# A change to a kernel

A Trainium2 kernel in raw Bass. Each change is traced through the code before it is run; then its result is given, and at the end why.

## The inputs

From the reference program:

~~~python
kernel_name = 'mk_conv_seq_d2_conv_nchw512_r4_376f6e'
~~~

The reference program's inputs, by name, type and shape:

~~~text
x: float32 [16, 128, 16, 16]
L0_conv_text_emb: float32 [192]
L0_conv_density_w: float32 [128]
L0_conv_density_b: float32 []
L0_conv_sparse_w: float32 [64, 128]
L0_conv_sparse_b: float32 [64]
L0_conv_text_w: float32 [64, 192]
L0_conv_text_b: float32 [64]
L0_conv_out_w: float32 [128, 64]
L0_conv_out_b: float32 [128]
L1_conv_Wq: float32 [16, 128]
L1_conv_bq: float32 [16]
L1_conv_Wk: float32 [16, 128]
L1_conv_bk: float32 [16]
L1_conv_Wv: float32 [128, 128]
L1_conv_bv: float32 [128]
L1_conv_gamma: float32 [1]
~~~

## The kernel

This version passes the check below. Lines that stand in the diff are not repeated here, as marked.

~~~python
from contextlib import ExitStack
import concourse.bass as bass
from concourse import mybir
from concourse.alu_op_type import AluOpType as ALU
ACT = mybir.ActivationFunctionType
AX = mybir.AxisListType
F32 = mybir.dt.float32
BF16 = mybir.dt.bfloat16
U32 = mybir.dt.uint32
TOPK = 25
# ... lines 11 to 17 stand in the diff
              ("text_wT", 2 * E), ("emb", 2)]
    at, columns = 0, {}
    for name, width in widths:
        columns[name] = slice(at, at + width)
        at += width
    return columns, at
def sparse_fusion_attention(nc, x, params, E, T, D, out):
    B, C, H, W = x.shape
    HW = H * W
    QUAD = 32
    GB = 128 // QUAD
# ... lines 29 to 55 stand in the diff
        fused = sb("fused", [128, B, HW])
        par = sb("par", [128, PAR_COLS])
        density_w_col, density_b_col = block_of("density_w", C), block_of("density_b", 128)
        gamma_col, bv_col, out_b_col = block_of("gamma", C), block_of("bv", C), block_of("out_b", C)
        bqk_col = block_of("bqk", 128)
        wvT_raw, wqkT, outwT = block_of("wvT", C), block_of("wqkT", C), block_of("outwT", E)
        sparse_rows = block_of("sparse_w", E)
        sparse_b_col, text_b_col = block_of("sparse_b", E), block_of("text_b", E)
        text_wT, emb_cols = block_of("text_wT", T // 2), block_of("emb", T // 2)
# ... lines 65 to 75 stand in the diff
        top8 = sb("top8", [128, 8])
# ... lines 77 to 111 stand in the diff
        keys_ready = sem("keys_ready")
        topk_step = sem("topk_step")
        mask_ready = sem("mask_ready")
        fused_done = sem("fused_done")
        fused_ready = sem("fused_ready")
        bcast_done = sem("bcast_done")
# ... lines 118 to 135 stand in the diff
        rsum_ready = sem("rsum_ready")
        att_ready = sem("att_ready")
        back_done = sem("back_done")
        res_ready = sem("res_ready")
        stored = sem("stored")
        block = ctx.enter_context(nc.Block())
        @block.sync
        def _(sp):
            sp.dma_start(par[:, 0:PAR_EARLY], params[:, 0:PAR_EARLY]).then_inc(par_in[0], 16)
# ... lines 145 to 265 stand in the diff
            def chain(ins):
                steps[0] += 1
# ... lines 268 to 302 stand in the diff
                                  SIGMOID_IS_ONE, ALU.add, ALU.min).then_inc(keys_ready, 1)
            def keys_from_below(h):
                dve.wait_ge(keys_ready, h + 1)
                chain(dve.tensor_scalar(key_a[:, h], key_b[:, h], SIGMOID_IS_ZERO, None, ALU.max))
            def top_k_round(h, r):
                keys, free = (key_a, key_b) if r % 2 == 0 else (key_b, key_a)
                chain(dve.max(top8[:], keys[:, h]))
                chain(dve.match_replace(out=free[:, h], in_to_replace=top8[:], in_values=keys[:, h],
                                        imm_value=TAKEN))
            def top_k_last(h):
                chain(dve.max(top8[:], key_b[:, h]))
                chain(dve.tensor_copy(last8[:, 0:TOPK % 8], top8[:, 0:TOPK % 8]))
                chain(dve.match_replace(out=key_a[:, h], in_to_replace=last8[:], in_values=key_b[:, h],
# ... lines 316 to 321 stand in the diff
            for r in range(3):
# ... lines 323 to 377 stand in the diff
                for j in range(GB):
                    if j % PB == 0:
                        pe.wait_ge(x_in[(GB * g + j) // PB], 16)
                    last = pe.matmul(bank[LOGITS_BANK[g // 2]][QUAD * j:QUAD * (j + 1), 0:HW],
                                     dens_w[:, g % 2, :], tok[:, GB * g + j, :],
                                     start=g % 2 == 0, stop=g % 2 == 1)
                if g % 2 == 1:
                    last.then_inc(logits_done, 1)
# ... lines 386 to 402 stand in the diff
            last.then_inc(text_done, 1)
            pe.wait_ge(fuse_ready, 1)
# ... lines 405 to 561 stand in the diff
           L1_conv_bk, L1_conv_Wv, L1_conv_bv, L1_conv_gamma):
    import numpy as _np
    import concourse.bacc as _bacc
    from concourse import mybir as _mybir
    from concourse.bass_utils import run_bass_kernel_spmd as _run
    C, E, T, D = x.shape[1], L0_conv_sparse_w.shape[0], L0_conv_text_w.shape[1], L1_conv_Wq.shape[0]
    columns, width = parameter_columns(C, E, T, D)
    params = _np.zeros((128, width), _np.float32)
    a = _np.asarray
    params[:, columns["density_w"]] = a(L0_conv_density_w)[:, None]
    params[:, columns["density_b"]] = a(L0_conv_density_b)
    params[:, columns["gamma"]] = a(L1_conv_gamma)[0]
    params[:, columns["bv"]] = a(L1_conv_bv)[:, None]
    params[:, columns["out_b"]] = a(L0_conv_out_b)[:, None]
    for row in range(0, 128, 2 * D):
        params[row:row + 2 * D:2, columns["bqk"]] = a(L1_conv_bq)[:, None]
        params[row + 1:row + 2 * D:2, columns["bqk"]] = a(L1_conv_bk)[:, None]
    params[:, columns["wvT"]] = a(L1_conv_Wv).T
    first = columns["wqkT"].start
    params[:, first:first + 2 * D:2] = a(L1_conv_Wq).T
    params[:, first + 1:first + 2 * D:2] = a(L1_conv_Wk).T
    params[0:E, columns["outwT"]] = a(L0_conv_out_w).T
    params[0:E, columns["sparse_w"]] = a(L0_conv_sparse_w)
    params[0:E, columns["sparse_b"]] = a(L0_conv_sparse_b)[:, None]
    params[0:E, columns["text_b"]] = a(L0_conv_text_b)[:, None]
    for t in range(2):
        first = columns["text_wT"].start + E * t
        params[0:T // 2, first:first + E] = a(L0_conv_text_w)[:, T // 2 * t:T // 2 * (t + 1)].T
        params[0:T // 2, columns["emb"].start + t] = a(L0_conv_text_emb)[T // 2 * t:T // 2 * (t + 1)]
    nc = _bacc.Bacc("TRN2", target_bir_lowering=False, num_devices=1)
    arrays = {"in_x_dram": _np.ascontiguousarray(x), "in_params_dram": params}
    ins = [nc.dram_tensor(name, v.shape, _mybir.dt.from_np(v.dtype), kind="ExternalInput").ap()
           for name, v in arrays.items()]
    outs = [nc.dram_tensor(f"out_{i}_dram", shape, _mybir.dt.from_np(_np.dtype(dtype)), kind="ExternalOutput").ap()
            for i, (shape, dtype) in enumerate(_OUTS)]
    sparse_fusion_attention(nc, *ins, E, T, D, *outs)
    r = _run(nc, [arrays], core_ids=[0])
    got = tuple(r.results[0][f"out_{i}_dram"] for i in range(len(_OUTS)))
    return got[0]
~~~

## The check

Each version is built for the chip and then run in the instruction-level simulator with its race detector on. The run must end, and the outputs must be finite and agree with the reference within bounds. A version can fail by a data race, a semaphore race, a deadlock, NaN or inf, wrong values, a read of memory that it has not written, or a refusal by the build. The simulator fills memory that was never written with NaN and refuses most reads of bytes that still belong to an earlier tile.

## Change 1, to the kernel above

~~~diff
--- before.py
+++ after.py
@@ -11,7 +11,6 @@
 SIGMOID_IS_ONE = 16.635532
 SIGMOID_IS_ZERO = -88.72284
 TAKEN = -3.0e38
-KEY_COPIES = [3, 2, 1]
 def parameter_columns(C, E, T, D):
     widths = [("density_w", 1), ("density_b", 1), ("gamma", 1), ("bv", 1), ("out_b", 1), ("bqk", 1),
               ("wvT", C), ("wqkT", 2 * D), ("outwT", C), ("sparse_w", C), ("sparse_b", 1), ("text_b", 1),
@@ -29,27 +28,34 @@
     G = B // GB
     PB = 2
     NP = B // PB
+    HP = NP // 2
     JC = HW // 128
-    NS = sum(KEY_COPIES)
-    KP = NS * D
-    STACK_DMAS = 2 * len(KEY_COPIES)
-    STACK_LOADS = [[0, 1], [2, 3]]
     HB = B // 2
     VC = C + 1
-    assert C == 128 and 2 * D == QUAD and B == G * GB and KP + QUAD == 128
+    assert C == 128 and 2 * D == QUAD and B == G * GB
     COLS, PAR_COLS = parameter_columns(C, E, T, D)
     PAR_EARLY = COLS["outwT"].start
-    parts_dram = nc.dram_tensor("parts_dram", (3, D, 2, B, HW), BF16, kind="Internal").ap()
-    part_write = parts_dram.rearrange("t d s b n -> t b (d s) n")
-    part_read = parts_dram.rearrange("t d s b n -> s (t d) (b n)")
     x_view = x.rearrange("b c h w -> c b (h w)")
     out_view = out.rearrange("b c h w -> c b (h w)")
+    def q_set(p):
+        return 2 * (p // HP) + p % 2
+    def first_group(p):
+        return 2 * (p % HP // 2)
+    def set_images(s):
+        p = HP * (s // 2) + s % 2
+        return [PB * p, PB * p + 1, PB * (p + 2), PB * (p + 2) + 1]
     with ExitStack() as ctx:
         def sb(name, shape, dt=F32):
             return ctx.enter_context(nc.sbuf_tensor(name, shape, dt))
         def sem(name):
             return ctx.enter_context(nc.semaphore(name))
-        bank = [ctx.enter_context(nc.psum_tensor(f"bank{i}", [128, 512], F32)) for i in range(8)]
+        bank0 = ctx.enter_context(nc.psum_tensor("bank0", [128, 512], F32))
+        s_bank = ctx.enter_context(nc.psum_tensor("s_bank", [128, PB, 512], F32))
+        t_bank = ctx.enter_context(nc.psum_tensor("t_bank", [128, PB, 512], F32))
+        o_bank = ctx.enter_context(nc.psum_tensor("o_bank", [128, PB, 512], F32))
+        bank7 = ctx.enter_context(nc.psum_tensor("bank7", [128, 512], F32))
+        bank = [bank0[:], s_bank[:, 0], s_bank[:, 1], t_bank[:, 0], t_bank[:, 1],
+                o_bank[:, 0], o_bank[:, 1], bank7[:]]
         def block_of(name, rows):
             return par[0:rows, COLS[name]]
         tok = sb("tok", [128, B, HW])
@@ -65,11 +71,19 @@
         wvT = sb("wvT", [C, C])
         gbv = sb("gbv", [C, 1])
         fuseT = sb("fuseT", [C, C])
+        e_bias = sb("e_bias", [E, 1])
         e_sum = sb("e_sum", [E, 1])
         c_col = sb("c_col", [C, 1])
         table_loader = sb("table_loader", [C, 1])
         dens_w = sb("dens_w", [C, 2, QUAD])
-        ident = sb("ident", [128, 128])
+        wq_even = sb("wq_even", [C, QUAD])
+        wk_even = sb("wk_even", [C, QUAD])
+        even_row = sb("even_row", [128, 1])
+        bq_even = sb("bq_even", [128, 1])
+        bk_even = sb("bk_even", [128, 1])
+        ident = sb("ident", [128, 129])
+        ident16 = sb("ident16", [128, 128], BF16)
+        ones16 = sb("ones16", [128, 128], BF16)
         idle_input = sb("idle_input", [128, 512], BF16)
         key_a = sb("key_a", [128, 2, HW])
         key_b = sb("key_b", [128, 2, HW])
@@ -77,35 +91,37 @@
         last8 = sb("last8", [128, 8])
         mask = sb("mask", [128, 2, HW], BF16)
         sel = sb("sel", [128, HB, 128], BF16)
-        rem1 = sb("rem1", [128, 2, HW])
-        parts = sb("parts", [128, G, 3, HW], BF16)
-        q_stack = sb("q_stack", [128, B, HW], BF16)
-        k_stack = sb("k_stack", [128, B, HW], BF16)
+        q_rows = sb("q_rows", [128, G, HW])
+        k_rows = sb("k_rows", [128, G, HW])
         val = sb("val", [128, B, JC, VC])
-        neg_max = sb("neg_max", [128, 2, JC, QUAD], BF16)
-        ident16 = sb("ident16", [128, 128], BF16)
-        ew = sb("ew", [128, 2, JC, HW])
-        rsum = sb("rsum", [128, 2, JC])
-        att = sb("att", [128, 2, JC, C])
+        neg_max = sb("neg_max", [128, 2, JC, 128], BF16)
+        neg_row = sb("neg_row", [128, 2, HW], BF16)
+        ew = sb("ew", [128, 2, PB, JC, HW])
+        rsum = sb("rsum", [128, 2, PB, JC])
+        att = sb("att", [128, 2, PB, JC, C])
         LOGITS_BANK = [0, 7]
-        MASK_BANK = [3, 4, 0, 3, 3, 4, 1, 2]
-        PART_ORDER = [(0, 0), (1, 0), (0, 1), (2, 0), (1, 1), (2, 1)]
+        MASK_BANK = [3, 4, 5, 6]
+        VAL_BANK = [0, 7, 0, 7, 0, 7, 3, 4]
         IDLE_PRODUCTS = 8
         x_in = [sem(f"x_in{i}") for i in range(NP)]
         par_in = [sem("par_in0"), sem("par_in1")]
         idle_ready = sem("idle_ready")
-        dens_w_zero = sem("dens_w_zero")
+        dve_const = sem("dve_const")
         dens_w_ready = sem("dens_w_ready")
+        qk_w_ready = sem("qk_w_ready")
+        bias_done = sem("bias_done")
+        bias_ready = sem("bias_ready")
         ident_zero = sem("ident_zero")
         ident_ready = sem("ident_ready")
+        ident16_ready = sem("ident16_ready")
         sel_zero = sem("sel_zero")
         const_ready = sem("const_ready")
-        shift_const = sem("shift_const")
         wvT_ready = sem("wvT_ready")
         fuse_done = sem("fuse_done")
         fuse_ready = sem("fuse_ready")
         text_done = sem("text_done")
         text_ready = sem("text_ready")
+        e_bias_ready = sem("e_bias_ready")
         c_done = sem("c_done")
         c_ready = sem("c_ready")
         logits_done = sem("logits_done")
@@ -118,18 +134,12 @@
         tok_ready = sem("tok_ready")
         qk_done = sem("qk_done")
         qk_ready = sem("qk_ready")
-        p0_ready = sem("p0_ready")
-        r1_ready = sem("r1_ready")
-        p1_ready = sem("p1_ready")
-        p2_ready = sem("p2_ready")
-        parts_out = [sem(f"parts_out{n}") for n in range(len(STACK_LOADS))]
-        stack_in = [sem(f"stack_in{n}") for n in range(len(STACK_LOADS))]
         val_done = sem("val_done")
         val_ready = sem("val_ready")
         s_done = sem("s_done")
         max_ready = sem("max_ready")
-        shift_done = sem("shift_done")
-        shift_ready = sem("shift_ready")
+        row_done = sem("row_done")
+        row_ready = sem("row_ready")
         st_done = sem("st_done")
         ew_ready = sem("ew_ready")
         att_done = sem("att_done")
@@ -145,121 +155,97 @@
             for i in range(NP):
                 sp.dma_start(tok[:, PB * i:PB * (i + 1), :],
                              x_view[:, PB * i:PB * (i + 1), :]).then_inc(x_in[i], 16)
-                if i == 0:
+                if i == 1:
                     sp.dma_start(par[:, PAR_EARLY:], params[:, PAR_EARLY:]).then_inc(par_in[1], 16)
-            for n, groups in enumerate(STACK_LOADS):
-                for t, k in PART_ORDER:
-                    g = groups[k]
-                    sp.wait_ge((p0_ready, p1_ready, p2_ready)[t], g + 1)
-                    sp.dma_start(part_write[t, GB * g:GB * (g + 1)], parts[:, g, t, :]
-                                 ).then_inc(parts_out[n], 16)
-                sp.wait_ge(parts_out[n], 16 * 3 * len(groups))
-                lo, hi = GB * groups[0], GB * (groups[-1] + 1)
-                queries, keys = part_read[0, :, HW * lo:HW * hi], part_read[1, :, HW * lo:HW * hi]
-                for part, copies in enumerate(KEY_COPIES):
-                    first = D * sum(KEY_COPIES[:part])
-                    rows = slice(first, first + D * copies)
-                    sp.dma_start(q_stack[rows, lo:hi, :], queries[0:D * copies]).then_inc(stack_in[n], 16)
-                    sp.dma_start(k_stack[rows, lo:hi, :],
-                                 keys[D * part:D * (part + 1)].unsqueeze(0).to_broadcast(
-                                     [copies, D, HW * (hi - lo)])).then_inc(stack_in[n], 16)
-            def store(b):
-                sp.wait_ge(res_ready, b + 1)
+            for p in range(NP - 1):
+                sp.wait_ge(res_ready, p + 1)
+                sp.dma_start(out_view[:, PB * p:PB * (p + 1), :],
+                             tok[:, PB * p:PB * (p + 1), :]).then_inc(stored, 16)
+            for i in range(PB):
+                b = PB * (NP - 1) + i
+                sp.wait_ge(res_ready, NP + i)
                 sp.dma_start(out_view[:, b, :], tok[:, b, :]).then_inc(stored, 16)
-            with sp.Fori(0, B - 2) as b:
-                store(b)
-            store(B - 2)
-            store(B - 1)
-            sp.wait_ge(stored, 16 * B)
+            sp.wait_ge(stored, 16 * (NP - 1 + PB))
         @block.gpsimd
         def _(pool):
+            pool.memset(ident[:], 0.0).then_inc(ident_zero, 1)
+            pool.wait_ge(ident_zero, 1)
+            pool.affine_select(out=ident[:], in_=ident[:], compare_op=ALU.not_equal, fill=1.0, base=0,
+                               pattern=[[-1, 129]], channel_multiplier=1).then_inc(ident_ready, 1)
             pool.memset(sel[:], 0.0).then_inc(sel_zero, 1)
             pool.wait_ge(sel_zero, 1)
             sel_view = sel[:].rearrange("p (g j) n -> p g j n", j=GB)
             pool.affine_select(out=sel_view, in_=sel_view, compare_op=ALU.not_equal, fill=1.0, base=0,
                                pattern=[[-1, 2], [-QUAD, GB], [0, 128]], channel_multiplier=1)
-            pool.memset(val[:, :, :, C:VC], 1.0).then_inc(const_ready, 1)
-            pool.memset(ident[:], 0.0).then_inc(ident_zero, 1)
-            pool.wait_ge(ident_zero, 1)
-            pool.affine_select(out=ident[:], in_=ident[:], compare_op=ALU.not_equal, fill=1.0, base=0,
-                               pattern=[[-1, 128]], channel_multiplier=1).then_inc(ident_ready, 1)
+            pool.memset(val[:, :, :, C:VC], 1.0)
+            pool.memset(ones16[:], 1.0)
+            pool.memset(neg_max[:], 0.0).then_inc(const_ready, 1)
             pool.wait_ge(ident_ready, 1)
-            pool.tensor_copy(ident16[:], ident[:]).then_inc(shift_const, 1)
-            pool.wait_ge(shift_const, 1)
-            pool.memset(neg_max[:], 0.0).then_inc(shift_const, 1)
-            pool.wait_ge(shift_const, 2)
-            pool.memset(k_stack[KP:128], 1.0).then_inc(shift_const, 1)
-            pool.wait_ge(shift_const, 3)
-            for g in range(G):
-                pool.wait_ge(p1_ready, g + 1)
-                pool.tensor_tensor(parts[:, g, 2, :], rem1[:, g % 2, :], parts[:, g, 1, :], ALU.subtract
-                                   ).then_inc(p2_ready, 1)
+            pool.tensor_copy(ident16[:], ident[:, 0:128]).then_inc(ident16_ready, 1)
         @block.scalar
         def _(act):
             act.wait_ge(par_in[0], 16)
             act.activation(table_loader[:], gamma_col, ACT.Exp)
+            act.wait_ge(fuse_done, 1)
+            act.copy(fuseT[:], bank[6][:, 0:C]).then_inc(fuse_ready, 1)
+            act.wait_ge(e_bias_ready, 1)
+            act.wait_ge(text_done, 1)
+            act.activation(e_sum[:], bank[5][0:E, 0:1], ACT.Identity, bias=e_bias[:]).then_inc(text_ready, 1)
             act.wait_ge(c_done, 1)
             act.activation(c_col[:], bank[5][:, 0:1], ACT.Identity, bias=out_b_col).then_inc(c_ready, 1)
             act.wait_ge(c_ready, 1)
             def fused_out(i):
                 act.wait_ge(fused_done, i + 1)
                 act.activation(fused[:, PB * i:PB * (i + 1), :],
-                               bank[1 + i % 2][:].rearrange("p (b n) -> p b n", b=PB),
+                               bank[1 + i % 2].rearrange("p (b n) -> p b n", b=PB),
                                ACT.Identity, bias=c_col[:]).then_inc(fused_ready, 1)
-            def first_part(g):
-                act.wait_ge(qk_done, g + 1)
-                act.activation(parts[:, g, 0, :], bank[5 + g % 2][:, 0:HW], ACT.Identity, bias=bqk_col
-                               ).then_inc(p0_ready, 1)
-            def second_part(g):
-                act.wait_ge(r1_ready, g + 1)
-                act.copy(parts[:, g, 1, :], rem1[:, g % 2, :]).then_inc(p1_ready, 1)
+            def qk_out(s):
+                if s == 0:
+                    act.wait_ge(bias_ready, 1)
+                act.wait_ge(qk_done, s + 1)
+                act.activation(q_rows[:, s, :], bank[5 + s % 2][:, 0:HW], ACT.Identity, bias=bq_even[:])
+                act.activation(k_rows[:, s, :], bank[5 + s % 2][:, HW:2 * HW], ACT.Identity, bias=bk_even[:]
+                               ).then_inc(qk_ready, 1)
             def val_out(i):
+                if i == 0:
+                    act.wait_ge(const_ready, 1)
                 act.wait_ge(val_done, i + 1)
                 act.copy(val[:, PB * i:PB * (i + 1), :, 0:C],
-                         bank[7 * (1 - i % 2)][:].rearrange("p (b j n) -> p b j n", b=PB, j=JC)
+                         bank[VAL_BANK[i]].rearrange("p (b j n) -> p b j n", b=PB, j=JC)
                          ).then_inc(val_ready, 1)
-            for i in range(4):
+            def row_out(p):
+                rows = slice(QUAD * first_group(p), QUAD * (first_group(p) + PB))
+                act.wait_ge(row_done, p + 1)
+                act.copy(neg_row[rows, p % 2, :], bank[0][rows, 0:HW]).then_inc(row_ready, 1)
+            def exp_step(p, i):
+                act.wait_ge(st_done, PB * p + i + 1)
+                if p >= 2:
+                    act.wait_ge(att_done, PB * (p - 2) + i + 1)
+                act.activation(ew[:, p % 2, i], t_bank[:, i].rearrange("p (j n) -> p j n", j=JC), ACT.Exp
+                               ).then_inc(ew_ready, 1)
+            for i in range(6):
                 fused_out(i)
-            first_part(0)
-            fused_out(4)
-            second_part(0)
-            first_part(1)
-            fused_out(5)
-            second_part(1)
+            val_out(0)
+            qk_out(0)
+            qk_out(1)
             fused_out(6)
             fused_out(7)
-            act.wait_ge(const_ready, 1)
-            for i in range(NP // 2):
+            for i in range(1, 6):
                 val_out(i)
-            first_part(2)
-            second_part(2)
-            val_out(4)
-            first_part(3)
-            second_part(3)
-            val_out(5)
-            def exp_step(b, s, reused):
-                act.wait_ge(st_done, b + 1)
-                if reused:
-                    act.wait_ge(att_done, b - 1)
-                act.activation(ew[:, s], bank[3 + s][:].rearrange("p (j n) -> p j n", j=JC), ACT.Exp
-                               ).then_inc(ew_ready, 1)
-            def shift_out(b, s):
-                act.wait_ge(shift_done, b + 1)
-                act.copy(q_stack[KP:128, b, :], bank[1 + s][KP:128, 0:HW]).then_inc(shift_ready, 1)
-            shift_out(0, 0)
+            qk_out(2)
+            qk_out(3)
             val_out(6)
-            shift_out(1, 1)
-            exp_step(0, 0, False)
-            exp_step(1, 1, False)
-            shift_out(2, 0)
+            row_out(0)
             val_out(7)
-            with act.Fori(1, B // 2 - 1) as i:
-                for s in range(2):
-                    shift_out(2 * i + s + 1, 1 - s)
-                    exp_step(2 * i + s, s, True)
-            shift_out(B - 1, 1)
-            exp_step(B - 2, 0, True)
-            exp_step(B - 1, 1, True)
+            row_out(1)
+            row_out(2)
+            for i in range(PB):
+                exp_step(0, i)
+            for p in range(1, NP):
+                for i in range(PB):
+                    exp_step(p, i)
+                if p + 2 < NP:
+                    row_out(p + 2)
         @block.vector
         def _(dve):
             steps = [0]
@@ -268,35 +254,37 @@
                 ins.then_inc(topk_step, 1)
                 dve.wait_ge(topk_step, steps[0])
             dve.memset(idle_input[:], 0.0).then_inc(idle_ready, 1)
-            dve.memset(dens_w[:], 0.0).then_inc(dens_w_zero, 1)
+            dve.memset(wq_even[:], 0.0)
+            dve.memset(wk_even[:], 0.0)
             dve.memset(last8[:], TAKEN)
-            dve.wait_ge(dens_w_zero, 1)
+            dve.memset(dens_w[:], 0.0).then_inc(dve_const, 1)
+            dve.wait_ge(dve_const, 1)
             dve.wait_ge(par_in[0], 16)
             for g in range(2):
                 last = dve.tensor_copy(dens_w[:, g, g:g + 1], density_w_col)
             last.then_inc(dens_w_ready, 1)
+            qk_pairs = wqkT.rearrange("c (d s) -> c d s", s=2)
+            dve.tensor_copy(wq_even[:].rearrange("c (d s) -> c d s", s=2)[:, :, 0], qk_pairs[:, :, 0])
+            dve.tensor_copy(wk_even[:].rearrange("c (d s) -> c d s", s=2)[:, :, 0], qk_pairs[:, :, 1]
+                            ).then_inc(qk_w_ready, 1)
             dve.tensor_scalar(wvT[:], wvT_raw, gamma_col, None, ALU.mult)
             dve.tensor_tensor(gbv[:], bv_col, gamma_col, ALU.mult).then_inc(wvT_ready, 1)
+            dve.wait_ge(ident_ready, 1)
+            dve.tensor_reduce(even_row[:], ident[:, 0:128].rearrange("p (d s) -> p d s", s=2)[:, :, 0],
+                              axis=AX.X, op=ALU.add).then_inc(dve_const, 1)
             dve.wait_ge(par_in[1], 16)
-            dve.wait_ge(fuse_done, 1)
-            dve.tensor_copy(fuseT[:], bank[6][:, 0:C]).then_inc(fuse_ready, 1)
-            dve.wait_ge(text_done, 1)
-            dve.tensor_scalar(e_sum[:], bank[5][0:E, 0:1], sparse_b_col, text_b_col, ALU.add, ALU.add
-                              ).then_inc(text_ready, 1)
+            dve.tensor_tensor(e_bias[:], sparse_b_col, text_b_col, ALU.add).then_inc(e_bias_ready, 1)
+            dve.wait_ge(dve_const, 2)
+            dve.tensor_tensor(bq_even[:], bqk_col, even_row[:], ALU.mult)
+            dve.wait_ge(bias_done, 1)
+            dve.tensor_tensor(bk_even[:], bank[6][:, 0:1], even_row[:], ALU.mult).then_inc(bias_ready, 1)
             def token_step(i):
                 pair = slice(PB * i, PB * (i + 1))
                 dve.wait_ge(fused_ready, i + 1)
                 dve.wait_ge(bcast_done, i + 1)
                 dve.copy_predicated(tok[:, pair, :],
-                                    bank[MASK_BANK[i]][:].rearrange("p (b n) -> p b n", b=PB).bitcast(U32),
+                                    bank[MASK_BANK[i % HP]].rearrange("p (b n) -> p b n", b=PB).bitcast(U32),
                                     fused[:, pair, :]).then_inc(tok_ready, 1)
-            def remainder(g):
-                dve.wait_ge(p0_ready, g + 1)
-                if g >= 2:
-                    dve.wait_ge(p2_ready, g - 1)
-                dve.scalar_tensor_tensor(out=rem1[:, g % 2, :], in0=bank[5 + g % 2][:, 0:HW],
-                                         scalar=bqk_col, in1=parts[:, g, 0, :],
-                                         op0=ALU.add, op1=ALU.subtract).then_inc(r1_ready, 1)
             def keys_out(h):
                 dve.wait_ge(logits_done, h + 1)
                 dve.tensor_scalar(key_b[:, h], bank[LOGITS_BANK[h]][:, 0:HW], density_b_col,
@@ -316,6 +304,15 @@
                                         imm_value=TAKEN))
                 dve.tensor_scalar(mask[:, h], key_a[:, h], TAKEN, None, ALU.is_equal
                                   ).then_inc(mask_ready, 1)
+            def max_step(p):
+                r = first_group(p)
+                dve.wait_ge(s_done, p + 1)
+                if p >= 2:
+                    dve.wait_ge(row_done, p - 1)
+                cols = neg_max[:, p % 2].rearrange("p c (r z) -> p r c z", z=QUAD)
+                dve.tensor_reduce(cols[:, r:r + PB, :, 0],
+                                  s_bank[:].rearrange("p i (c n) -> p i c n", c=JC),
+                                  axis=AX.X, op=ALU.max, negate=True).then_inc(max_ready, 1)
             assert TOPK // 8 == 3
             keys_out(0)
             keys_from_below(0)
@@ -323,55 +320,49 @@
                 top_k_round(0, r)
             top_k_last(0)
             keys_out(1)
-            for i in range(NP // 2):
+            for i in range(HP):
                 token_step(i)
-            remainder(0)
             keys_from_below(1)
-            top_k_round(1, 0)
-            remainder(1)
-            top_k_round(1, 1)
-            top_k_round(1, 2)
+            for r in range(3):
+                top_k_round(1, r)
             top_k_last(1)
-            for i in range(NP // 2, NP):
+            for i in range(HP, NP):
                 token_step(i)
-            remainder(2)
-            remainder(3)
-            def max_step(b, s):
-                dve.wait_ge(s_done, b + 1)
-                dve.tensor_reduce(neg_max[:, s, :, 0], bank[1 + s][:].rearrange("p (c n) -> p c n", c=JC),
-                                  axis=AX.X, op=ALU.max, negate=True).then_inc(max_ready, 1)
-            def norm_step(b, s):
-                o = bank[5 + s][:].rearrange("p (c n) -> p c n", c=JC)
-                dve.wait_ge(att_done, b + 1)
-                dve.reciprocal(rsum[:, s, :], o[:, :, C]).then_inc(rsum_ready, 1)
-                dve.wait_ge(rsum_ready, b + 1)
-                dve.tensor_tensor(att[:, s], o[:, :, 0:C],
-                                  rsum[:, s, :].unsqueeze(2).to_broadcast([128, JC, C]),
+            dve.wait_ge(const_ready, 1)
+            for p in range(3):
+                max_step(p)
+            o_all = o_bank[:].rearrange("p i (c n) -> p i c n", c=JC)
+            def norm_step(p, images, n):
+                dve.wait_ge(att_done, PB * p + images.stop)
+                if p >= 2:
+                    dve.wait_ge(back_done, p - 1)
+                dve.reciprocal(rsum[:, p % 2, images, :], o_all[:, images, :, C]).then_inc(rsum_ready, 1)
+                dve.wait_ge(rsum_ready, n)
+                k = images.stop - images.start
+                dve.tensor_tensor(att[:, p % 2, images], o_all[:, images, :, 0:C],
+                                  rsum[:, p % 2, images, :].unsqueeze(3).to_broadcast([128, k, JC, C]),
                                   ALU.mult).then_inc(att_ready, 1)
-            def result_step(b, s):
-                dve.wait_ge(back_done, b + 1)
-                dve.scalar_tensor_tensor(out=tok[:, b, :], in0=bank[7 * (1 - s)][:, 0:HW],
-                                         scalar=gbv[:], in1=tok[:, b, :],
+            def result_step(p, images, n):
+                dve.wait_ge(back_done, n)
+                at = tok[:, PB * p + images.start:PB * p + images.stop, :]
+                dve.scalar_tensor_tensor(out=at,
+                                         in0=bank[7].rearrange("p (b n) -> p b n", b=PB)[:, images, :],
+                                         scalar=gbv[:], in1=at,
                                          op0=ALU.add, op1=ALU.add).then_inc(res_ready, 1)
+            both = slice(0, PB)
             dve.wait_ge(wvT_ready, 1)
-            dve.wait_ge(shift_const, 3)
-            for b in range(4):
-                max_step(b, b % 2)
-            norm_step(0, 0)
-            max_step(4, 0)
-            norm_step(1, 1)
-            result_step(0, 0)
-            with dve.Fori(1, B // 2 - 2) as i:
-                for s in range(2):
-                    max_step(2 * i + s + 3, 1 - s)
-                    norm_step(2 * i + s, s)
-                    result_step(2 * i + s - 1, 1 - s)
-            for b in range(B - 4, B):
-                if b + 3 < B:
-                    max_step(b + 3, (b + 3) % 2)
-                norm_step(b, b % 2)
-                result_step(b - 1, (b - 1) % 2)
-            result_step(B - 1, (B - 1) % 2)
+            for p in range(NP - 1):
+                if p + 3 < NP:
+                    max_step(p + 3)
+                norm_step(p, both, p + 1)
+                if p >= 1:
+                    result_step(p - 1, both, p)
+            for i in range(PB):
+                norm_step(NP - 1, slice(i, i + 1), NP + i)
+                if i == 0:
+                    result_step(NP - 2, both, NP - 1)
+            for i in range(PB):
+                result_step(NP - 1, slice(i, i + 1), NP + i)
         @block.tensor
         def _(pe):
             def density(g):
@@ -386,17 +377,17 @@
             def fuse(i):
                 if i >= 2:
                     pe.wait_ge(fused_ready, i - 1)
-                pe.matmul(bank[1 + i % 2][:], fuseT[:],
+                pe.matmul(bank[1 + i % 2], fuseT[:],
                           tok[:, PB * i:PB * (i + 1), :].rearrange("p b n -> p (b n)"),
                           start=True, stop=True).then_inc(fused_done, 1)
             pe.wait_ge(idle_ready, 1)
             for _ in range(IDLE_PRODUCTS):
-                pe.matmul(bank[3][:], idle_input[:, 0:128], idle_input[:], start=True, stop=True)
+                pe.matmul(bank[3], idle_input[:, 0:128], idle_input[:], start=True, stop=True)
             pe.wait_ge(dens_w_ready, 1)
             density(0)
+            density(1)
             pe.wait_ge(par_in[1], 16)
             pe.matmul(bank[6][:, 0:C], sparse_rows, outwT, start=True, stop=True).then_inc(fuse_done, 1)
-            density(1)
             for t in range(2):
                 last = pe.matmul(bank[5][0:E, 0:1], text_wT[:, E * t:E * (t + 1)], emb_cols[:, t:t + 1],
                                  start=t == 0, stop=t == 1)
@@ -405,157 +396,175 @@
             fuse(0)
             pe.wait_ge(text_ready, 1)
             pe.matmul(bank[5][:, 0:1], outwT, e_sum[:], start=True, stop=True).then_inc(c_done, 1)
+            density(2)
             fuse(1)
-            density(2)
             density(3)
+            pe.wait_ge(ident_ready, 1)
+            pe.matmul(bank[6][:, 0:1], ident[:, 1:129], bqk_col, start=True, stop=True).then_inc(bias_done, 1)
             fuse(2)
             fuse(3)
             def broadcast(i):
-                if i == 2:
-                    pe.wait_ge(keys_ready, 1)
-                if i == 3:
-                    pe.wait_ge(tok_ready, 1)
-                if i == 4:
-                    pe.wait_ge(tok_ready, 4)
-                if i == 6:
-                    pe.wait_ge(fused_ready, NP)
+                if i == HP - 2:
+                    pe.wait_ge(c_ready, 1)
+                if i == HP - 1:
+                    pe.wait_ge(bias_ready, 1)
+                if i >= HP:
+                    pe.wait_ge(tok_ready, i - HP + 1)
+                if i >= HP + 2:
+                    pe.wait_ge(qk_ready, i - HP - 1)
                 for b in range(PB * i, PB * (i + 1)):
-                    last = pe.matmul(bank[MASK_BANK[i]][:, HW * (b % PB):HW * (b % PB + 1)],
+                    last = pe.matmul(bank[MASK_BANK[i % HP]][:, HW * (b % PB):HW * (b % PB + 1)],
                                      sel[:, b % HB, :], mask[:, b // HB], start=True, stop=True)
                 last.then_inc(bcast_done, 1)
-            def project(g):
-                if g == 0:
-                    pe.wait_ge(c_ready, 1)
-                if g >= 2:
-                    pe.wait_ge(r1_ready, g - 1)
-                for j in range(GB):
-                    if j % PB == 0:
-                        pe.wait_ge(tok_ready, (GB * g + j) // PB + 1)
-                    last = pe.matmul(bank[5 + g % 2][QUAD * j:QUAD * (j + 1), 0:HW], wqkT,
-                                     tok[:, GB * g + j, :], start=True, stop=True)
+            def project(s):
+                images = set_images(s)
+                if s == 0:
+                    pe.wait_ge(qk_w_ready, 1)
+                pe.wait_ge(tok_ready, images[-1] // PB + 1)
+                for n, weights in enumerate((wq_even, wk_even)):
+                    for j, b in enumerate(images):
+                        last = pe.matmul(bank[5 + s % 2][QUAD * j:QUAD * (j + 1), HW * n:HW * (n + 1)],
+                                         weights[:], tok[:, b, :], start=True, stop=True)
                 last.then_inc(qk_done, 1)
             def values(i):
                 if i == 0:
+                    pe.wait_ge(keys_ready, 1)
+                    pe.wait_ge(wvT_ready, 1)
+                if i == 1:
                     pe.wait_ge(keys_ready, 2)
-                    pe.wait_ge(wvT_ready, 1)
-                if i >= 2:
+                if 2 <= i < HP + 2:
                     pe.wait_ge(val_ready, i - 1)
+                pe.wait_ge(tok_ready, max(i, VAL_BANK[i] + 2 if i >= HP + 2 else 0) + 1)
                 for c in range(PB * JC):
-                    last = pe.matmul(bank[7 * (1 - i % 2)][:, 128 * c:128 * (c + 1)],
+                    last = pe.matmul(bank[VAL_BANK[i]][:, 128 * c:128 * (c + 1)],
                                      tok[:, PB * i + c // JC, 128 * (c % JC):128 * (c % JC + 1)],
                                      wvT[:], start=True, stop=True)
                 last.then_inc(val_done, 1)
+            def group(p, i):
+                r = QUAD * (first_group(p) + i)
+                return slice(r, r + QUAD)
+            def scores(p, c):
+                for i in range(PB):
+                    rows, s = group(p, i), q_set(p)
+                    last = pe.matmul(s_bank[:, i, HW * c:HW * (c + 1)],
+                                     q_rows[rows, s, 128 * c:128 * (c + 1)], k_rows[rows, s, :],
+                                     start=True, stop=True)
+                if c == JC - 1:
+                    last.then_inc(s_done, 1)
+            def scores_free(p):
+                if p == 0:
+                    pe.wait_ge(fused_ready, NP)
+                if p > 0:
+                    pe.wait_ge(max_ready, p)
+                pe.wait_ge(qk_ready, q_set(p) + 1)
+            def shift_rows(p):
+                pe.wait_ge(max_ready, p + 1)
+                if p == 0:
+                    pe.wait_ge(ident16_ready, 1)
+                    pe.wait_ge(val_ready, HP + 1)
+                if p > 0:
+                    pe.wait_ge(row_ready, p)
+                for c in range(JC):
+                    last = pe.matmul(bank[0][:, 128 * c:128 * (c + 1)], neg_max[:, p % 2, c, :], ident16[:],
+                                     start=True, stop=True)
+                last.then_inc(row_done, 1)
+            def scores_shift(p):
+                pe.wait_ge(row_ready, p + 1)
+                if p == 0:
+                    pe.wait_ge(val_ready, NP)
+                if p > 0:
+                    pe.wait_ge(ew_ready, PB * p)
+                for i in range(PB):
+                    rows = group(p, i)
+                    pe.matmul(t_bank[:, i, :], ones16[rows, :],
+                              neg_row[rows, p % 2, :].unsqueeze(1).to_broadcast([QUAD, JC, HW]),
+                              start=True, stop=False)
+            def scores_transposed(p, c):
+                for i in range(PB):
+                    rows, s = group(p, i), q_set(p)
+                    last = pe.matmul(t_bank[:, i, HW * c:HW * (c + 1)],
+                                     k_rows[rows, s, 128 * c:128 * (c + 1)], q_rows[rows, s, :],
+                                     start=False, stop=c == JC - 1)
+                    if c == JC - 1:
+                        last.then_inc(st_done, 1)
+            def attend(p):
+                for i in range(PB):
+                    pe.wait_ge(ew_ready, PB * p + i + 1)
+                    if p > 0:
+                        pe.wait_ge(att_ready, p)
+                    for c in range(JC):
+                        for j in range(JC):
+                            last = pe.matmul(o_bank[:, i, HW * c:HW * c + VC],
+                                             ew[:, p % 2, i, j, 128 * c:128 * (c + 1)],
+                                             val[:, PB * p + i, j, :],
+                                             start=j == 0, stop=j == JC - 1)
+                    last.then_inc(att_done, 1)
+            def back(p, images):
+                if p > 0:
+                    pe.wait_ge(res_ready, p)
+                for i in images:
+                    for c in range(JC):
+                        last = pe.transpose(bank[7][:, HW * i + 128 * c:HW * i + 128 * (c + 1)],
+                                            att[:, p % 2, i, c, :], ident[:, 0:128])
+                last.then_inc(back_done, 1)
             pe.wait_ge(const_ready, 1)
             pe.wait_ge(mask_ready, 1)
-            broadcast(0)
-            broadcast(1)
-            broadcast(2)
+            for i in range(HP):
+                broadcast(i)
             fuse(4)
+            fuse(5)
+            values(0)
             project(0)
-            broadcast(3)
             project(1)
-            fuse(5)
             fuse(6)
             fuse(7)
-            values(0)
-            values(1)
-            values(2)
+            for i in range(1, HP):
+                values(i)
+            scores_free(0)
+            for c in range(JC):
+                scores(0, c)
             pe.wait_ge(mask_ready, 2)
-            for i in range(NP // 2, NP):
+            for i in range(HP, NP):
                 broadcast(i)
-            values(3)
+            values(4)
+            values(5)
             project(2)
-            values(4)
             project(3)
-            values(5)
-            def scores(b, s):
+            scores_free(1)
+            for c in range(JC):
+                scores(1, c)
+            values(6)
+            shift_rows(0)
+            values(7)
+            shift_rows(1)
+            scores_free(2)
+            for c in range(JC):
+                scores(2, c)
+            scores_shift(0)
+            for c in range(JC):
+                scores_transposed(0, c)
+            shift_rows(2)
+            for p in range(NP):
+                if p + 1 < NP:
+                    scores_shift(p + 1)
+                if p + 3 < NP:
+                    scores_free(p + 3)
                 for c in range(JC):
-                    last = pe.matmul(bank[1 + s][:, HW * c:HW * (c + 1)],
-                                     q_stack[0:KP, b, 128 * c:128 * (c + 1)], k_stack[0:KP, b, :],
-                                     start=True, stop=True)
-                last.then_inc(s_done, 1)
-            def shift(b, s):
-                pe.wait_ge(max_ready, b + 1)
-                for c in range(JC):
-                    last = pe.matmul(bank[1 + s][KP:128, 128 * c:128 * (c + 1)], neg_max[:, s, c, :],
-                                     ident16[:], start=True, stop=True)
-                last.then_inc(shift_done, 1)
-            def scores_transposed(b, s, reused):
-                pe.wait_ge(shift_ready, b + 1)
-                if reused:
-                    pe.wait_ge(ew_ready, b - 1)
-                for c in range(JC):
-                    last = pe.matmul(bank[3 + s][:, HW * c:HW * (c + 1)],
-                                     k_stack[:, b, 128 * c:128 * (c + 1)], q_stack[:, b, :],
-                                     start=True, stop=True)
-                last.then_inc(st_done, 1)
-            def attend(b, s, reused):
-                pe.wait_ge(ew_ready, b + 1)
-                if reused:
-                    pe.wait_ge(att_ready, b - 1)
-                for c in range(JC):
-                    for j in range(JC):
-                        last = pe.matmul(bank[5 + s][:, HW * c:HW * c + VC],
-                                         ew[:, s, j, 128 * c:128 * (c + 1)], val[:, b, j, :],
-                                         start=j == 0, stop=j == JC - 1)
-                last.then_inc(att_done, 1)
-            def back(b, s, reused):
-                pe.wait_ge(att_ready, b + 1)
-                if reused:
-                    pe.wait_ge(res_ready, b - 1)
-                for c in range(JC):
-                    last = pe.transpose(bank[7 * (1 - s)][:, 128 * c:128 * (c + 1)], att[:, s, c, :],
-                                        ident[:])
-                last.then_inc(back_done, 1)
-            def step(b, s):
-                scores_transposed(b + 1, 1 - s, True)
-                scores(b + 3, 1 - s)
-                shift(b + 2, s)
-                attend(b, s, True)
-                back(b - 1, 1 - s, True)
-            pe.wait_ge(stack_in[0], 16 * STACK_DMAS)
-            pe.wait_ge(tok_ready, NP)
-            pe.wait_ge(shift_const, 3)
-            scores(0, 0)
-            scores(1, 1)
-            values(6)
-            shift(0, 0)
-            values(7)
-            shift(1, 1)
-            pe.wait_ge(shift_ready, 1)
-            scores(2, 0)
-            scores_transposed(0, 0, False)
-            scores_transposed(1, 1, False)
-            scores(3, 1)
-            shift(2, 0)
-            pe.wait_ge(r1_ready, G)
-            pe.wait_ge(val_ready, NP - 2)
-            attend(0, 0, False)
-            scores_transposed(2, 0, True)
-            scores(4, 0)
-            shift(3, 1)
-            attend(1, 1, False)
-            pe.wait_ge(val_ready, NP)
-            pe.wait_ge(ident_ready, 1)
-            back(0, 0, False)
-            with pe.Fori(1, HB // 2 - 2) as i:
-                step(2 * i, 0)
-                step(2 * i + 1, 1)
-            step(HB - 4, 0)
-            pe.wait_ge(stack_in[1], 16 * STACK_DMAS)
-            step(HB - 3, 1)
-            with pe.Fori(HB // 2 - 1, B // 2 - 2) as i:
-                step(2 * i, 0)
-                step(2 * i + 1, 1)
-            step(B - 4, 0)
-            for b in range(B - 3, B):
-                if b + 1 < B:
-                    scores_transposed(b + 1, (b + 1) % 2, True)
-                if b + 2 < B:
-                    shift(b + 2, b % 2)
-                attend(b, b % 2, True)
-                back(b - 1, (b - 1) % 2, True)
-            back(B - 1, 1, True)
+                    if p + 1 < NP:
+                        scores_transposed(p + 1, c)
+                    if p + 3 < NP:
+                        scores(p + 3, c)
+                if p < NP - 1:
+                    attend(p)
+                if p >= 1:
+                    pe.wait_ge(att_ready, p)
+                    back(p - 1, range(PB))
+                if p + 3 < NP:
+                    shift_rows(p + 3)
+            attend(NP - 1)
+            for i in range(PB):
+                pe.wait_ge(att_ready, NP + i)
+                back(NP - 1, range(i, i + 1))
 _OUTS = [((16, 128, 16, 16), 'float32')]
 def kernel(x, L0_conv_text_emb, L0_conv_density_w, L0_conv_density_b, L0_conv_sparse_w, L0_conv_sparse_b,
            L0_conv_text_w, L0_conv_text_b, L0_conv_out_w, L0_conv_out_b, L1_conv_Wq, L1_conv_bq, L1_conv_Wk,
~~~

### Trace

1. Hunks, in order.
- Constants: `KEY_COPIES`, the key/query stacks, `parts_dram` and `rem1` go. `HP`, `q_set`, `first_group` and `set_images` arrive.
- PSUM: `bank0`, three two-bank tensors and `bank7` replace eight tensors. `bank` becomes a list of APs.
- SBUF: `wq_even`, `wk_even`, biases, `ident` of 129 columns, `ones16`, `q_rows`, `k_rows`, `neg_row`, and larger `ew`, `rsum`, `att`.
- Semaphores: `dve_const`, `qk_w_ready`, `bias_*`, `row_*`, `ident16_ready` and `e_bias_ready` are new.
- SP: stores by pair, the last pair by image.
- Pool: reordered constants.
- ACT: fuse/text evacuation, `qk_out`, `row_out`, `exp_step` by image.
- DVE: even weights, pairwise max, norm and result.
- PE: new order, 32-row scores, a shift accumulated in `t_bank`, attend/back by pair, and a split tail.

2. Indices. B=16, HW=256, NP=8, HP=4, JC=2. `set_images` gives [0,1,4,5], [2,3,6,7], [8,9,12,13], [10,11,14,15]. Pair 0 uses set 0 group 0; pair 2 uses set 0 group 2; pair 5 uses set 3 group 0; pair 7 uses set 3 group 2. These agree with the image lists. `project` waits for `tok_ready` 3, 4, 7, 8, enough for every image.

3. Do zeros stand in the odd rows? `wq_even` and `wk_even` are memset before `dve_const` reaches 1, and DVE waits for it before the even columns are copied. `even_row` sums the even identity columns: 1 on even partitions. The bias product with `ident[:, 1:129]` gives `bqk[m+1]`, so even m gets bk; column 128 is zero. `dve_const` 2 guards `even_row`, `bias_done` guards bank 6. Odd rows contribute zero.

4. Startup cycle? PE fuse -> ACT `fuse_ready`; DVE supplies `e_bias_ready` before waiting on `bias_done`; ACT supplies `text_ready`; PE reaches the bias product before `fuse(2)`. `ident_ready` depends only on Pool. No cycle. PE's read of `bqk_col` is covered through `dens_w_ready`, which follows DVE's `par_in[0]` wait.

5. Banks 3 to 6 in the front part. Broadcast 2 waits `c_ready`, broadcast 3 `bias_ready`. Broadcasts 4..7 wait `tok_ready` 1..4, and 6, 7 also `qk_ready` 1, 2. Projects reuse banks 5 and 6 after the token readers. `values(6)` in bank 3 waits `tok_ready` 7, and `values(7)` in bank 4 waits 8, past token steps 4 and 5. Bank 0 goes from `values(4)` to `shift_rows(0)` after `val_ready` 5. `scores_shift(0)` waits `val_ready` 8.

6. Does the shift carry the right maximum? `neg_max` places the value of image i at column 32*(first_group+i). The identity product puts it in that row of bank 0, the other 31 rows being zero. Stale columns of pair 0 lie in groups 0 and 1, while pair 2 copies rows 64:128 only. Ones times the 32 rows gives the query's negative maximum for both key blocks. The first product has `start=True` over all 512 columns; the two others add with `start=False`. `stop` is set only on the second half, and the PSUM page says `last_mm` has no observable effect. Values are right. The broadcast moving operand is [32,2,256], 512 elements, equal to the output's count.

7. Row tiles: images 0 and 1 use different row groups but different banks. A later pair in the same bank waits on `max_ready` or `ew_ready`. The row-tile collision does not arise.

8. Reuse of buffers. `max_step(2)` waits `row_done` 1, the reader of slot 0. `row_out(4)` follows `exp_step(2)`, hence `scores_shift(2)`. `exp_step(2,i)` waits `att_done` 1 or 2. `norm_step(2)` waits `back_done` 1. `attend(1)` waits `att_ready` 1. A middle trip, p=3: `scores_shift(4)` needs `row_ready` 5 and `ew_ready` 8; `row_out(4)` has `row_done` 5 from the end of p=1; `scores_free(6)` needs `max_ready` 6 from DVE trip 2. It advances.

9. Operands. DVE takes one PSUM tensor in the norm, bias and result instructions, and each matmul output stays in one bank. Pool touches only SBUF. The constants' single increment on the last memset covers the earlier ones, as each core goes in order.

10. Last pair, p=7. The loop issues `back(6)` after `att_ready` 7, then `attend(7)` gives `att_done` 15 and 16 in banks 5 and 6. DVE runs norm image 0 (`att_ready` 8), `result_step(6)` (`res_ready` 7), norm image 1 (`att_ready` 9), result image 0, result image 1. Counts of `rsum_ready`, `back_done` and the stores (8, 9; total 144) match. No deadlock.

11. Are the tail's bank 7 accesses ordered? `back(7,[0])` waits `att_ready` 8 and `res_ready` 7, writes columns 0:256 and raises `back_done` to 8. `back(7,[1])` waits `att_ready` 9, while its other wait, `pe.wait_ge(res_ready, p)`, is still 7. It writes columns 256:512. DVE, directly after norm image 1, runs `result_step(NP - 1, slice(0, 1), 8)`, which waits only `back_done` 8 and reads bank 7 columns 0:256. Nothing makes PE wait for `res_ready` 8 or DVE for `back_done` 9.

12. The bytes differ, but the bank and all four quadrants are the same. The Trainium skill's PSUM page says a TensorE write beside a VectorE read of one bank and quadrant collides even at disjoint columns, and asks for guards by bank. The increment to 9 releases PE at the moment DVE turns to its read, with `back_done` 8 probably already met, so the two overlap in time.

13. Ranking: the arithmetic, counts and other reuses close. The finding is the unordered bank 7 pair in the tail, a PSUM bank conflict. The remaining doubt is whether the detector judges by bank or by bytes; by bytes the version should pass. The forecast is a data race.

Verdict before the run: it fails with a data race (chance of passing: 42 in 100).

### Result

The version failed with a data race.

~~~text
PsumBankConflict: PSUM bank conflict (core 0): PE WRITE(bank7) and the earlier DVE READ(bank7) both use PSUM bank 7, partitions 0-31, and nothing orders them: the earlier instruction is DVE instruction #81 and engine PE is only synchronized with DVE instructions through #80.
Prior Instruction I-393 : DVE TensorScalarPtr wait:S[back_done]>=8 out=[dt.float32@tok_set+3584:[[4096, 128], [1, 256]]] in=[dt.float32@bank7_set:[[512, 128], [1, 256]], dt.float32@gbv_set:[[1, 128], [1, 1]], dt.float32@tok_set+3584:[[4096, 128], [1, 256]]] op0=AluOpType.add reverse0=False op1=AluOpType.add reverse1=False apply_transpose=False is_tensor_scalar_addr=False is_scalar_tensor_tensor=True is_tensor_tensor_scan=False negate_second_output=False  update:S[res_ready]++1
Current Instruction I-852 :  PE Matmult wait:S[res_ready]>=7 out=[dt.float32@bank7_set+256:[[512, 128], [1, 128]]] in=[dt.float32@ident_set:[[129, 128], [1, 128]], dt.float32@att_set+768:[[1024, 128], [1, 128]]] start_tensor_calc=True stop_tensor_calc=True is_transpose=True tile_size=(128, 128) tile_position=(0, 0) 
~~~

## Trying a fix

Step 11 found it: the PE write waiting for `res_ready` 7 is `back(7, [1])`, DVE #81 is the image 0 `result_step` behind `back_done` 8. The repair can make that write wait for `res_ready` 8; adding `images.start` does so and leaves full-pair calls unchanged.

~~~diff
--- before.py
+++ after.py
@@ -502,5 +502,5 @@
             def back(p, images):
                 if p > 0:
-                    pe.wait_ge(res_ready, p)
+                    pe.wait_ge(res_ready, p + images.start)
                 for i in images:
                     for c in range(JC):
~~~

Full-pair calls start at 0 and keep their counts. In the tail the waits become 7 and 8. Image 0's result needs only `back_done` 8, which `back(7, [0])` raises first, so DVE reaches `res_ready` 8 without the second transpose and no cycle forms. Image 1's result then follows `back_done` 9. The remaining risk is the output comparison, which the stopped run never reached; steps 3 and 6 support the arithmetic. Chance of passing: 90 in 100.

The patched version passed the check.

The run confirms that the wait for `res_ready` 8 removes the conflict and that the order completes with right outputs; the patched version was not run on a chip. The patch cures the fault. It gives up the overlap of image 1's transposes with image 0's `result_step` in the last pair, while stores and norms stay split by image. The same wait could stand in the tail loop, as `NP - 1 + i`.

## Why change 1 failed

The deciding rule comes from the message and the Trainium skill's PSUM page: a TensorE write and a VectorE read of one bank and quadrant collide even at disjoint columns. The page reports error 1004 and mostly wrong read data, so a chip is exposed whenever the two overlap. Before the change, `bank[7 * (1 - s)]` put successive images in different banks, and `back` waited for `res_ready` b-1, so the bank's previous reader had finished.

The trace in hindsight. The forecast was right, by the real cause. Step 11 decided it, and step 12 gave the bank rule. The doubt in step 13, "whether the detector judges by bank or by bytes", is settled: it judges by bank, since the columns 0:256 and 256:512 are disjoint. The trace named no second fault, and the patched version showed none.

To carry over. When a change splits one PSUM evacuation into finer steps, recount the producer's wait for each piece and compare by bank and quadrant: pieces in separate columns of one bank and quadrant still need either an order between write and read, or a different bank or quadrant for one of them.
